# Split of the first input group's load and even/odd folding into two patch ranges, with a shorter tensor-engine warm-up

A Trainium2 kernel in raw Bass, reviewed for correctness before it was run.

## The reference

~~~python
import numpy as np
import jax
import jax.numpy as jnp
def _softmax(x, axis=-1):
    return jax.nn.softmax(x, axis=axis)
def _gelu(x):
    return jax.nn.gelu(x, approximate=True)
def _silu(x):
    return jax.nn.silu(x)
def _sigmoid(x):
    return jax.nn.sigmoid(x)
def _layernorm(x, axis=-1, eps=1e-05):
    m = jnp.mean(x, axis=axis, keepdims=True)
    v = jnp.var(x, axis=axis, keepdims=True)
    return (x - m) / jnp.sqrt(v + eps)
def _scatter_add(tgt, idx, src, axis=0):
    return tgt.at[idx].add(src)
def _segment_sum(src, seg, n):
    return jax.ops.segment_sum(src, seg, n)
kernel_name = 'mk_audio_tower_d1_tok_audfeat512_r4_853c15'
def setup_inputs(seed: int=0):
    np.random.seed(seed)
    _w = jnp.asarray
    def _rec_inputs():
        import jax
        import jax.numpy as jnp
        _rk = jax.random.key(seed)
        x = -0.000124254 + 0.999853 * jax.random.normal(jax.random.fold_in(_rk, 1), (8, 64, 1000), jnp.float32)
        return x
    x = _rec_inputs()
    def _L0_tok_setup():
        import jax, jax.numpy as jnp
        import numpy as np
        key = jax.random.key(seed)
        k_x, k_w1, k_w2 = jax.random.split(key, 3)
        P = 200
        in_f = 2 * (P // 2 + 1)
        hid = 4 * in_f
        D = 128
        x = jax.random.normal(k_x, (128, 64, 1000), dtype=jnp.float32)
        W1 = jax.random.normal(k_w1, (in_f, hid), dtype=jnp.float32) * (1.0 / np.sqrt(in_f))
        b1 = jnp.zeros((hid,), dtype=jnp.float32)
        W2 = jax.random.normal(k_w2, (hid, D), dtype=jnp.float32) * (1.0 / np.sqrt(hid))
        b2 = jnp.zeros((D,), dtype=jnp.float32)
        return {'x': x, 'W1': W1, 'b1': b1, 'W2': W2, 'b2': b2, 'patch_size': P}
    _L0_tok_all = _L0_tok_setup()
    _L0_tok_in = {k: v for k, v in _L0_tok_all.items() if k in ('W1', 'b1', 'W2', 'b2')}
    del _L0_tok_all
    def _L0_attn_setup():
        import jax, jax.numpy as jnp
        import numpy as np
        D_MODEL, D_STATE, BATCH, SEQ = (128, 32, 8, 1024)
        def _hippo(n):
            i = np.arange(n)[:, None].astype(np.float64)
            j = np.arange(n)[None, :].astype(np.float64)
            P = np.where(i > j, np.sqrt(2 * i + 1) * np.sqrt(2 * j + 1), 0.0)
            P = P + np.diag(np.arange(1, n + 1).astype(np.float64))
            return (-P).astype(np.float32)
        def _reference_tuple_inner(x, A, B, C, D, log_dt, W_out, b_out):
            n = A.shape[0]
            dt = jnp.mean(jnp.clip(jnp.exp(log_dt), 0.0001, 1.0))
            I = jnp.eye(n, dtype=x.dtype)
            inv_term = jnp.linalg.inv(I - 0.5 * dt * A)
            A_bar = (I + 0.5 * dt * A) @ inv_term
            B_bar = dt * (inv_term @ B)
            uB = jnp.einsum('bsd,nd->bsn', x, B_bar)
            s0 = jnp.zeros((x.shape[0], n), dtype=x.dtype)
            def step(state, ub_t):
                state = jnp.tanh(state @ A_bar.T + ub_t)
                return (state, state)
            final_state, states = jax.lax.scan(step, s0, jnp.swapaxes(uB, 0, 1))
            states = jnp.swapaxes(states, 0, 1)
            y = jnp.einsum('bsn,dn->bsd', states, C) + x * D
            y = y @ W_out.T + b_out
            return (y, final_state)
        key = jax.random.key(seed)
        k0, k1, k2, k3 = jax.random.split(key, 4)
        x = jax.random.normal(k0, (BATCH, SEQ, D_MODEL), dtype=jnp.float32)
        A = jnp.asarray(_hippo(D_STATE))
        B = jax.random.normal(k1, (D_STATE, D_MODEL), dtype=jnp.float32) / np.float32(np.sqrt(D_MODEL))
        C = jax.random.normal(k2, (D_MODEL, D_STATE), dtype=jnp.float32) / np.float32(np.sqrt(D_STATE))
        D = jnp.ones((D_MODEL,), dtype=jnp.float32)
        log_dt = jnp.zeros((D_MODEL,), dtype=jnp.float32)
        W_out = jax.random.normal(k3, (D_MODEL, D_MODEL), dtype=jnp.float32) / np.float32(np.sqrt(D_MODEL))
        b_out = jnp.zeros((D_MODEL,), dtype=jnp.float32)
        return {'x': x, 'A': A, 'B': B, 'C': C, 'D': D, 'log_dt': log_dt, 'W_out': W_out, 'b_out': b_out}
    _L0_attn_all = _L0_attn_setup()
    _L0_attn_in = {k: v for k, v in _L0_attn_all.items() if k in ('A', 'B', 'C', 'D', 'log_dt', 'W_out', 'b_out')}
    del _L0_attn_all
    def _L0_ffn_setup():
        import jax, jax.numpy as jnp
        import numpy as np
        B, T, D, H = (64, 128, 128, 256)
        def _linear_params(key, out_dim, in_dim):
            kw, kb = jax.random.split(key)
            bound = 1.0 / np.sqrt(in_dim)
            W = jax.random.uniform(kw, (out_dim, in_dim), jnp.float32, -bound, bound)
            b = jax.random.uniform(kb, (out_dim,), jnp.float32, -bound, bound)
            return (W, b)
        key = jax.random.key(seed)
        ks = jax.random.split(key, 8)
        x = jax.random.normal(ks[0], (B, T, D), jnp.float32)
        Wuz, buz = _linear_params(ks[1], H, D)
        Wwz, bwz = _linear_params(ks[2], H, H)
        Wur, bur = _linear_params(ks[3], H, D)
        Wwr, bwr = _linear_params(ks[4], H, H)
        Wu, bu = _linear_params(ks[5], H, D)
        Ww, bw = _linear_params(ks[6], H, H)
        Wo, bo = _linear_params(ks[7], D, H)
        return dict(x=x, Wuz=Wuz, buz=buz, Wwz=Wwz, bwz=bwz, Wur=Wur, bur=bur, Wwr=Wwr, bwr=bwr, Wu=Wu, bu=bu, Ww=Ww, bw=bw, Wo=Wo, bo=bo)
    _L0_ffn_all = _L0_ffn_setup()
    _L0_ffn_in = {k: v for k, v in _L0_ffn_all.items() if k in ('Wuz', 'buz', 'Wwz', 'bwz', 'Wur', 'bur', 'Wwr', 'bwr', 'Wu', 'bu', 'Ww', 'bw', 'Wo', 'bo')}
    del _L0_ffn_all
    return {'x': x, 'L0_tok_W1': _L0_tok_in['W1'], 'L0_tok_b1': _L0_tok_in['b1'], 'L0_tok_W2': _L0_tok_in['W2'], 'L0_tok_b2': _L0_tok_in['b2'], 'L0_attn_A': _L0_attn_in['A'], 'L0_attn_B': _L0_attn_in['B'], 'L0_attn_C': _L0_attn_in['C'], 'L0_attn_D': _L0_attn_in['D'], 'L0_attn_log_dt': _L0_attn_in['log_dt'], 'L0_attn_W_out': _L0_attn_in['W_out'], 'L0_attn_b_out': _L0_attn_in['b_out'], 'L0_ffn_Wuz': _L0_ffn_in['Wuz'], 'L0_ffn_buz': _L0_ffn_in['buz'], 'L0_ffn_Wwz': _L0_ffn_in['Wwz'], 'L0_ffn_bwz': _L0_ffn_in['bwz'], 'L0_ffn_Wur': _L0_ffn_in['Wur'], 'L0_ffn_bur': _L0_ffn_in['bur'], 'L0_ffn_Wwr': _L0_ffn_in['Wwr'], 'L0_ffn_bwr': _L0_ffn_in['bwr'], 'L0_ffn_Wu': _L0_ffn_in['Wu'], 'L0_ffn_bu': _L0_ffn_in['bu'], 'L0_ffn_Ww': _L0_ffn_in['Ww'], 'L0_ffn_bw': _L0_ffn_in['bw'], 'L0_ffn_Wo': _L0_ffn_in['Wo'], 'L0_ffn_bo': _L0_ffn_in['bo']}
def reference(x, L0_tok_W1, L0_tok_b1, L0_tok_W2, L0_tok_b2, L0_attn_A, L0_attn_B, L0_attn_C, L0_attn_D, L0_attn_log_dt, L0_attn_W_out, L0_attn_b_out, L0_ffn_Wuz, L0_ffn_buz, L0_ffn_Wwz, L0_ffn_bwz, L0_ffn_Wur, L0_ffn_bur, L0_ffn_Wwr, L0_ffn_bwr, L0_ffn_Wu, L0_ffn_bu, L0_ffn_Ww, L0_ffn_bw, L0_ffn_Wo, L0_ffn_bo):
    import jax
    import jax.numpy as jnp
    def _L0_tok_ref(x, W1, b1, W2, b2, patch_size):
        import jax, jax.numpy as jnp
        import numpy as np
        B, C, T = x.shape
        S = T // patch_size
        xp = x.reshape(B, C, S, patch_size)
        fr = jnp.fft.rfft(xp, axis=-1)
        feats = jnp.concatenate([jnp.abs(fr), jnp.angle(fr)], axis=-1)
        h = jax.nn.gelu(feats @ W1 + b1, approximate=False)
        out = h @ W2 + b2
        return out.reshape(B, C * S, -1)
    def _L0_attn_ref(x, A, B, C, D, log_dt, W_out, b_out):
        import jax, jax.numpy as jnp
        import numpy as np
        D_MODEL, D_STATE, BATCH, SEQ = (128, 32, 8, 1024)
        def _hippo(n):
            i = np.arange(n)[:, None].astype(np.float64)
            j = np.arange(n)[None, :].astype(np.float64)
            P = np.where(i > j, np.sqrt(2 * i + 1) * np.sqrt(2 * j + 1), 0.0)
            P = P + np.diag(np.arange(1, n + 1).astype(np.float64))
            return (-P).astype(np.float32)
        def _reference_tuple_inner(x, A, B, C, D, log_dt, W_out, b_out):
            n = A.shape[0]
            dt = jnp.mean(jnp.clip(jnp.exp(log_dt), 0.0001, 1.0))
            I = jnp.eye(n, dtype=x.dtype)
            inv_term = jnp.linalg.inv(I - 0.5 * dt * A)
            A_bar = (I + 0.5 * dt * A) @ inv_term
            B_bar = dt * (inv_term @ B)
            uB = jnp.einsum('bsd,nd->bsn', x, B_bar)
            s0 = jnp.zeros((x.shape[0], n), dtype=x.dtype)
            def step(state, ub_t):
                state = jnp.tanh(state @ A_bar.T + ub_t)
                return (state, state)
            final_state, states = jax.lax.scan(step, s0, jnp.swapaxes(uB, 0, 1))
            states = jnp.swapaxes(states, 0, 1)
            y = jnp.einsum('bsn,dn->bsd', states, C) + x * D
            y = y @ W_out.T + b_out
            return (y, final_state)
        return _reference_tuple_inner(x, A, B, C, D, log_dt, W_out, b_out)[0]
    def _L0_ffn_ref(x, Wuz, buz, Wwz, bwz, Wur, bur, Wwr, bwr, Wu, bu, Ww, bw, Wo, bo):
        import jax, jax.numpy as jnp
        import numpy as np
        B, T, D, H = (64, 128, 128, 256)
        def _linear_params(key, out_dim, in_dim):
            kw, kb = jax.random.split(key)
            bound = 1.0 / np.sqrt(in_dim)
            W = jax.random.uniform(kw, (out_dim, in_dim), jnp.float32, -bound, bound)
            b = jax.random.uniform(kb, (out_dim,), jnp.float32, -bound, bound)
            return (W, b)
        b_, t_, _ = x.shape
        h_dim = Wwz.shape[0]
        xz = (jnp.einsum('btd,hd->bth', x, Wuz) + buz).transpose(1, 0, 2)
        xr = (jnp.einsum('btd,hd->bth', x, Wur) + bur).transpose(1, 0, 2)
        xc = (jnp.einsum('btd,hd->bth', x, Wu) + bu).transpose(1, 0, 2)
        def step(h, inp):
            xz_t, xr_t, xc_t = inp
            z = jax.nn.sigmoid(xz_t + h @ Wwz.T + bwz)
            r = jax.nn.sigmoid(xr_t + h @ Wwr.T + bwr)
            c = jnp.tanh(xc_t + h * r @ Ww.T + bw)
            h_new = z * h + (1.0 - z) * c
            return (h_new, h_new)
        h0 = jnp.zeros((b_, h_dim), x.dtype)
        _, hs = jax.lax.scan(step, h0, (xz, xr, xc))
        out = jax.nn.sigmoid(jnp.einsum('tbh,dh->btd', hs, Wo) + bo)
        return out
    h = _L0_tok_ref(x, L0_tok_W1, L0_tok_b1, L0_tok_W2, L0_tok_b2, 200)
    h = h + _L0_attn_ref(_layernorm(h, axis=-1), L0_attn_A, L0_attn_B, L0_attn_C, L0_attn_D, L0_attn_log_dt, L0_attn_W_out, L0_attn_b_out)
    h = h + _L0_ffn_ref(_layernorm(h, axis=-1), L0_ffn_Wuz, L0_ffn_buz, L0_ffn_Wwz, L0_ffn_bwz, L0_ffn_Wur, L0_ffn_bur, L0_ffn_Wwr, L0_ffn_bwr, L0_ffn_Wu, L0_ffn_bu, L0_ffn_Ww, L0_ffn_bw, L0_ffn_Wo, L0_ffn_bo)
    return h
_drawn_inputs = setup_inputs
def setup_inputs(seed=0):
    import zlib
    import numpy as np
    out = dict(_drawn_inputs(seed))
    spreads = {'L0_tok_b1': (0.0, 0.726),
     'L0_tok_b2': (0.0, 0.488),
     'L0_attn_D': (1.0, 0.547),
     'L0_attn_log_dt': (0.0, 2.0),
     'L0_attn_b_out': (0.0, 0.527)}
    factors = {'L0_ffn_Wuz': 8.0,
     'L0_ffn_buz': 66.03,
     'L0_ffn_Wwz': 8.0,
     'L0_ffn_bwz': 73.316,
     'L0_ffn_Wur': 8.0,
     'L0_ffn_bur': 63.63,
     'L0_ffn_Wwr': 8.0,
     'L0_ffn_bwr': 78.077,
     'L0_ffn_Wu': 5.63,
     'L0_ffn_bu': 23.399,
     'L0_ffn_Ww': 8.0,
     'L0_ffn_bw': 24.05,
     'L0_ffn_Wo': 5.757,
     'L0_ffn_bo': 61.43}
    for name, (base, spread) in spreads.items():
        noise = np.random.default_rng([zlib.crc32(name.encode()), seed]).standard_normal(out[name].shape)
        drawn = base * np.exp(spread * noise) if base else spread * noise
        out[name] = jnp.asarray(drawn.astype(out[name].dtype))
    for name, factor in factors.items():
        out[name] = (out[name] * factor).astype(out[name].dtype)
    return out
~~~

## The kernel before

This version passed the check below.

Parts that the change does not touch are left out, as marked.

~~~python
from contextlib import ExitStack
import concourse.bass as bass
from concourse import mybir
ALU = mybir.AluOpType
ACT = mybir.ActivationFunctionType
F32 = mybir.dt.float32
BF16 = mybir.dt.bfloat16
F16 = mybir.dt.float16
U32 = mybir.dt.uint32
AX = mybir.AxisListType.X
PI = 3.141592653589793
TINY = 1e-30
TINY_POWER = 1e-34
EPS = 1e-5
NEWTON = 40
WARM = 47
BUSY = 6
EARLY = 6
XT_PIECE, SKIP_PIECE = 4, 6
SQRT_PIECE, ATAN_PIECE = 4, 2
SCAN_FROM = 5, 0
BAR_AT = 4, 5
WEIGHTS_AT = {(5, 0): 0, (5, 1): 1, (5, 4): 2, (5, 5): 3, (5, 6): 4}
WEIGHT_BANKS = (1, 2, 1, 2, 1)
W_SCALE = 2.0 ** 8
H_SCALE = 2.0 ** 14
A_SCALE = 2.0 ** 4
S_SCALE = A_SCALE * H_SCALE
G_SCALE = W_SCALE * H_SCALE
W_CLAMP = 60000.0
OUT_AT, NORM_AT, TRANSPOSE_AT, LOGIT_AT, GATES_AT = 2, 4, 5, 6, 7
RESULT_AT = 8
SEED_AT = 1
GATE_BANKS = 3, 1, 4, 5
X2_AT, BITS_AT, SEEDS_AT, INPUTS_AT = 4, 4, (4, 5), 6
SPECTRA_LATE = 1
W1_ROWS = 96
LAST_ROWS_AT = 2
LATE = 3
LATE_FREE = 0, 1, 4, 6, 13
LATE_ACT = {0: 0, 1: 2, 4: 4, 6: 8, 13: 14}
LATE_DVE = {1: (3, 5, 7, 9), 4: (5, 7, 9, 11), 13: (14, 15, 19, 21)}
def audio_tower(nc, x, W1, b1, W2, b2, A, Bm, C, D, log_dt, W_out, b_out,
                Wuz, buz, Wwz, bwz, Wur, bur, Wwr, bwr, Wu, bu, Ww, bw, Wo, bo, dft, out):
    NB, NC, LEN = x.shape
    KP = dft.shape[0]
    PATCH = 2 * KP
    NS = LEN // PATCH
    NF = PATCH // 2 + 1
    T = NC * NS
    NT = T * NB
    HID = W1.shape[1]
    DM = W2.shape[1]
    N = A.shape[0]
    H = Wwz.shape[0]
    KH = H // 128
    CH = 16
    CT = CH * NB
    NCH = T // CH
    MC = -(-HID // 128)
    ML = HID - 128 * (MC - 1)
    NP = 4
    CP = NC // NP
    PT = CP * NS * NB
    QS = (-(-PT // CT) + 1) // 2, (PT // CT) // 2
    NG = 2 * NP - 1
    GM = QS[0] * CT
    HS = 0, GM, PT
    KEPT = NCH - LATE
    S0 = -(-NS // 2)
    NCOPY = 128 // N
    SF = 2 * CH
    assert CT == 128 and DM == 128 and KH == 2 and CP * NB == 128 and PT % CT == 0 and GM <= 512 and H == 256 and N == 32
    with ExitStack() as ctx:
        def sb(name, shape, dt=F32):
            return ctx.enter_context(nc.sbuf_tensor(name, shape, dt))
        def sem(name):
            return ctx.enter_context(nc.semaphore(name))
        x_sb = sb("x_sb", [128, NP, LEN])
        cos_sb = sb("cos_sb", [KP + 1, NF])
        sin_sb = sb("sin_sb", [KP - 1, NF])
        even = sb("even", [128, NP, NS, KP + 1])
        odd = sb("odd", [128, NP, NS, KP - 1])
        ident = sb("ident", [128, 128])
        ident_bf = sb("ident_bf", [128, 128], BF16)
        evenT = sb("evenT", [KP + 1, PT])
        oddT = sb("oddT", [KP - 1, PT])
        magT = sb("magT", [NF, NT])
        angT = sb("angT", [NF, NT])
# ... lines 90 to 125 left out
        WDT = sb("WDT", [128, DM])
        C_sb = sb("C_sb", [DM, N])
        WCT = sb("WCT", [128, DM])
        Dcol = sb("Dcol", [DM, 1])
        A_sb = sb("A_sb", [N, N])
        AT = sb("AT", [N, N])
# ... lines 132 to 143 left out
        DY = sb("DY", [128, 128])
# ... lines 145 to 170 left out
        SW = KH * NB
# ... lines 172 to 186 left out
        ps = ctx.enter_context(nc.psum_tensor("ps", [128, 8, 512], F32))
        def bank(i, p=128, w=512):
            return ps[0:p, i, 0:w]
        def ps_patT(k, g, h):
            return bank(k + (4 if (g, h) == (0, 1) else 0), KP - 1 if k else KP + 1)
        def ps_re(g, h):
            return bank(6 if (g, h) == (0, 1) else 2, NF, HS[h + 1] - HS[h])
        def ps_im(g, h):
            return bank(7 if (g, h) == (0, 1) else 3, NF, HS[h + 1] - HS[h])
        ps_hid = [bank(4), bank(5)]
        ps_out, ps_row = bank(6), bank(7)
# ... lines 198 to 200 left out
        def gate_columns(g, c):
            return ps_c[c % 2] if g == 2 else ps_rz[g][:, c % 2]
        ps_s = bank(0, 128, 2 * CT).rearrange("p (q k b) -> p q k b", q=2, k=CH)
        ps_a = bank(1, 128, 128)
        ps_p = bank(2, 128, CT)
        ps_o = bank(7, 128, DM)
        x_in = [sem(f"x_in{g}") for g in range(NP)]
        dft_in = sem("dft_in")
        parts_done = [sem(f"parts_done{g}") for g in range(NP)]
        w1_in = sem("w1_in")
        w2_in = sem("w2_in")
# ... lines 212 to 310 left out
        def patches(h):
            s0, s1 = (0, S0) if h == 0 else (S0, NS)
            return s0, s1, slice(128 * s0, 128 * s1)
        def group(n):
            if n >= NG:
# ... lines 316 to 319 left out
        def out_bank(n):
            return ps_out if n < NG else ps_out_late
        def row_bank(n):
            return ps_row if n < NG else ps_row_late
        def late_items():
            items = []
            for d in range(LATE):
                ups = [("up", NG + d, m, half) for m in range(MC) for half in range(2)]
                rows = [("transpose", NG + d - 1, 0, 0)] if d else []
                rest = [("skip", NG + d - 1, 0, 0)] if d else []
                items += ups[0:4] + rows + ups[4:6] + rest + ups[6:]
                items += [("down", NG + d, m, 0) for m in range(MC)]
# ... lines 332 to 337 left out
        LATE_AT = late_items()
        LATE_GELU, LATE_COPY, LATE_RESIDUAL, LATE_ROWS = {}, {}, {}, {}
# ... lines 340 to 349 left out
        def msize(m):
            return 128 if m < MC - 1 else ML
        def gate_cols(m):
            return slice(m * NB, (m + 1) * NB)
        HALVES = 2 * NEWTON
        def blocked(n, m, slot):
            if slot == 1 and n % 2 and (n > 3 or m < MC - 2):
                return True
            if n in (2, 4) and slot and m in (XT_PIECE, SKIP_PIECE):
                return True
            if n in (2, 4) and (m, slot) == (SQRT_PIECE + 2, 0):
                return True
            if (n, m, slot) in ((0, 0, 0), (1, 0, 0), (0, SQRT_PIECE + 2, 1), (2, SQRT_PIECE + 1, 1), (4, SQRT_PIECE + 1, 1)):
                return True
            return n in (1, 3, 5) and (m, slot) in ((ATAN_PIECE + 1, 2), (ATAN_PIECE + 2, 0))
        SLOTS, taken = {}, EARLY
        SCANS, scanned = {}, 0
        for n in range(NG):
            for m in range(MC):
                for slot in range(3):
                    if blocked(n, m, slot):
                        continue
                    if taken < HALVES:
                        SLOTS[n, m, slot] = taken
                        taken += 1
                    if (n, m) >= SCAN_FROM and scanned < 2 * CH:
                        SCANS[n, m, slot] = scanned
                        scanned += 1
        assert taken == HALVES and scanned == 2 * CH and max(SLOTS) < BAR_AT + (2,), (taken, scanned, max(SLOTS))
        def newton_bank(i):
            at = [key[0] for key, j in SLOTS.items() if j == i]
            b = 3 if i < EARLY else 2 if at[0] % 2 else 7
            return bank(b, 128, N), bank(b, 128, 2 * N)
        OUT_T = out.rearrange("b t d -> t b d")
        def split_weights(eng, ops, g):
            src, rest, done = wT[:, g, :], wres[:, g, :], wp_done[g]
            part = [w.rearrange("p k h -> p (k h)") for w in (w_first[:, g], w_rest[:, 0, g], w_rest[:, 1, g])]
            eng.wait_ge(wT_done, g + 1)
            ops.tensor_scalar(part[0], src, W_CLAMP, -W_CLAMP, ALU.min, ALU.max).then_inc(done, 1)
            eng.wait_ge(done, 1)
            ops.tensor_tensor(rest, src, part[0], ALU.subtract).then_inc(done, 1)
            eng.wait_ge(done, 2)
            ops.tensor_copy(part[1], rest).then_inc(done, 1)
            eng.wait_ge(done, 3)
            ops.tensor_tensor(part[2], rest, part[1], ALU.subtract).then_inc(done, 1)
        def patch_columns(tile, h):
            s0, s1, _ = patches(h)
            return tile.rearrange("p (c s b) -> p s b c", s=NS, b=NB)[:, s0:s1]
        def psum_columns(tile, h):
            s0, s1, cols = patches(h)
            return tile[:, 0:cols.stop - cols.start].rearrange("p (s b c) -> p s b c", b=NB, c=CP)
        def even_odd(eng, ops, g):
            xs = x_sb[:, g, :].rearrange("p (s n) -> p s n", s=NS)
            eng.wait_ge(x_in[g], 16)
            ops.tensor_copy(even[:, g, :, 0:KP + 1:KP], xs[:, :, 0:KP + 1:KP])
            ops.tensor_tensor(even[:, g, :, 1:KP], xs[:, :, 1:KP], xs[:, :, 2 * KP - 1:KP:-1], ALU.add)
            return ops.tensor_tensor(odd[:, g], xs[:, :, 1:KP], xs[:, :, 2 * KP - 1:KP:-1],
                                     ALU.subtract).then_inc(parts_done[g], 1)
        def scan(v, dst):
            return v.tensor_tensor_scan(out=dst, data0=coef[:].rearrange("p s i -> p (s i)"),
                                        data1=addend[:].rearrange("p s i -> p (s i)"), initial=0.0,
                                        op0=ALU.mult, op1=ALU.add)
        block = ctx.enter_context(nc.Block())
        @block.sync
        def _(sp):
            def load(g):
                sp.dma_start(x_sb[:, g, :], x[:, CP * g:CP * (g + 1), :]).then_inc(x_in[g], 16)
            load(0)
            sp.dma_start(cos_sb[0:KP], dft[:, 0, 0, :]).then_inc(dft_in, 16)
            sp.dma_start(cos_sb[KP:KP + 1], dft[0:1, 1, 0, :]).then_inc(dft_in, 16)
            sp.dma_start(sin_sb[:], dft[1:KP, 0, 1, :]).then_inc(dft_in, 16)
            load(1)
            sp.dma_start(B_sb[:], Bm).then_inc(ssm_in, 16)
            sp.dma_start(C_sb[:], C).then_inc(ssm_in, 16)
            sp.dma_start(Dcol[:], D.rearrange("(d a) -> d a", a=1)).then_inc(ssm_in, 16)
            sp.dma_start(Wout_sb[:], W_out).then_inc(ssm_in, 16)
            for i, v in enumerate((b2, b_out, bo)):
                sp.dma_start(vec_rows[:, i, :], v.rearrange("(a d) -> a d", a=1)).then_inc(ssm_in, 16)
            for p0, p1 in ((0, W1_ROWS), (W1_ROWS, NF)):
                sp.dma_start(W1_sb[p0:p1], W1.rearrange("(k p) h -> p k h", p=NF)[p0:p1]).then_inc(w1_in, 16)
            sp.dma_start(W2_sb[:, 0:MC - 1, :],
                         W2[0:128 * (MC - 1), :].rearrange("(m p) d -> p m d", p=128)).then_inc(w2_in, 16)
            sp.dma_start(W2_sb[0:ML, MC - 1, :], W2[128 * (MC - 1):HID, :]).then_inc(w2_in, 16)
            for g in range(2, NP):
                load(g)
            for g, (w, u) in enumerate(((Wwr, Wur), (Wwz, Wuz), (Ww, Wu))):
                sp.dma_start(wnat[:, g, :, :], w.rearrange("(m p) k -> p m k", p=128)).then_inc(gru_in, 16)
                sp.dma_start(wunat[:, g, :, :], u.rearrange("(m p) k -> p m k", p=128)).then_inc(gru_in, 16)
            sp.dma_start(wonat[:], Wo).then_inc(gru_in, 16)
            def store(c):
                sp.wait_ge(res_done, c + 1)
                sp.dma_start(OUT_T[bass.ds(c * CH, CH)], res[:]).then_inc(out_dma, 16)
            for c in range(NCH):
                store(c)
            sp.wait_ge(out_dma, 16 * NCH)
        @block.gpsimd
        def _(pool):
            pool.memset(ident[:], 0.0).then_inc(su_pool, 1)
            pool.memset(bias_rows[:], 0.0).then_inc(su_pool, 1)
            pool.wait_ge(su_pool, 2)
            pool.affine_select(out=ident[:], in_=ident[:], compare_op=ALU.not_equal, fill=1.0, base=0,
                               pattern=[[-1, 128]], channel_multiplier=1).then_inc(consts, 1)
            pool.memset(ones_row[:], 1.0).then_inc(consts, 1)
            pool.memset(ones_sq[:], 1.0).then_inc(consts, 1)
            pool.memset(expo_ln[:], -0.5).then_inc(consts, 1)
            for z in (Xn[:], DY[:], step_w[:], AbarT[:].rearrange("p c n -> p (c n)"),
                      states[:].rearrange("p q t -> p (q t)")):
                pool.memset(z, 0.0).then_inc(consts, 1)
            pool.memset(coef[:].rearrange("p a n -> p (a n)"), 0.0).then_inc(consts, 1)
            pool.memset(addend[:].rearrange("p a n -> p (a n)"), 0.0).then_inc(consts, 1)
            pool.memset(hseq[:].rearrange("p a b n -> p (a b n)"), 0.0).then_inc(consts, 1)
            pool.memset(h_hi[:].rearrange("p a n -> p (a n)"), 0.0).then_inc(consts, 1)
            pool.memset(h_lo[:], 0.0).then_inc(consts, 1)
            pool.memset(zeros[:], 0.0).then_inc(consts, 1)
            pool.memset(WCT[:], 0.0).then_inc(consts, 1)
            pool.wait_ge(consts, 1)
            pool.tensor_copy(ident_bf[:], ident[:]).then_inc(bf_ident, 1)
            pool.tensor_copy(eye[:], ident[:, 0:N]).then_inc(bf_ident, 1)
            pool.wait_ge(consts, 16)
            pool.tensor_copy(Xn[0:N, :], ident[0:N, 0:N]).then_inc(bf_ident, 1)
            pool.tensor_scalar(step_w[0:N, 0:N], ident[0:N, 0:N], 2.0, None, ALU.mult).then_inc(bf_ident, 1)
            pool.tensor_scalar(eye_s[:], ident[0:N, 0:N], S_SCALE, None, ALU.mult).then_inc(bf_ident, 1)
            for i in range(NCOPY):
                pool.tensor_copy(copies[:, i, :], ident[:, 0:N]).then_inc(bf_ident, 1)
# ... lines 474 to 481 left out
            def tok_head(n):
                nq = group(n)[1]
                pool.wait_ge(mv_done, n + 1)
                pool.tensor_scalar(var_eps[:, 0:nq], mv[:, 0:nq, 1], EPS, None, ALU.add).then_inc(ve_done, 1)
                pool.wait_ge(ve_done, n + 1)
                pool.tensor_tensor(rstd[:, 0:nq], var_eps[:, 0:nq], expo_ln[:, 0:nq], ALU.pow).then_inc(rstd_done, 1)
# ... lines 488 to 490 left out
                for q in range(nq):
                    last = pool.tensor_tensor(h1b[:, q, :], h1[:, q, :], bout_bc[:], ALU.add)
                last.then_inc(h1b_done, 1)
            def post(c):
                pool.wait_ge(mv2_done, c + 1)
                pool.sem_inc(pool_passed, 1)
                pool.tensor_scalar(vare2[:], mv2[:, 1:2], EPS, None, ALU.add).then_inc(ve2_done, 1)
                pool.wait_ge(ve2_done, c + 1)
                pool.tensor_tensor(rstd2[:], vare2[:], expo_ln[:, 0:1], ALU.pow).then_inc(rstd2_done, 1)
                pool.tensor_scalar(hres[:, bass.ds(c * DM, DM)], h2[:], 0.5, None, ALU.add).then_inc(h2_stored, 1)
            def copy_states(c, half):
                s0 = half * (CH // 2)
                pool.wait_ge(h_lo_done, CH * c + s0 + CH // 2)
                pool.wait_ge(h_full, CH * c + s0 + CH // 2)
                pool.sem_inc(pool_passed, 1)
                pool.tensor_copy(hchunk[:, :, s0:s0 + CH // 2].rearrange("p k t b -> p t k b"),
                                 hseq[:, s0:s0 + CH // 2, :, 1].rearrange("p t (k b) -> p t k b", k=KH)
                                 ).then_inc(hchunk_done, 1)
            def body(c, first, last):
# ... lines 510 to 522 left out
            pool.wait_ge(ang_done, 2)
            even_odd(pool, pool, 2)
            pool.wait_ge(su_act, 5)
            for n in range(1, NG):
# ... lines 527 to 529 left out
                if n == 2:
                    even_odd(pool, pool, 3)
                if n == NG - 2:
                    split_weights(pool, pool, 0)
# ... lines 534 to 540 left out
        def _(act):
# ... lines 542 to 572 left out
            def newton(i):
                ps_nt, ps_nx = newton_bank(i)
                if i % 2 == 0:
                    act.wait_ge(nt_psum, i // 2 + 1)
                    a.activation(DY[0:N, 0:N], ps_nt[0:N, :], ACT.Copy).then_inc(dn_done, 1)
                else:
                    act.wait_ge(nx_psum, i // 2 + 1)
                    a.activation(Xn[N:2 * N, :], ps_nx[N:2 * N, 0:N], ACT.Copy).then_inc(xy_done, 1)
# ... lines 581 to 623 left out
            def copy_weights(i):
                act.wait_ge(su_pe, 4 + i)
                if i < 3:
                    a.activation(wT[:, i, :], bank(WEIGHT_BANKS[i]), ACT.Copy,
                                 scale=W_SCALE * (0.5 if i == 2 else 1.0)).then_inc(wT_done, 1)
                elif i == 3:
                    a.activation(WuT[:, 0:4, :].rearrange("p a d -> p (a d)"), bank(WEIGHT_BANKS[3]), ACT.Copy,
                                 scale=G_SCALE).then_inc(wT_done, 1)
                else:
                    b = WEIGHT_BANKS[4]
                    a.activation(WuT[:, 4:6, :].rearrange("p a d -> p (a d)"), ps[:, b, 0:256], ACT.Copy,
# ... lines 635 to 660 left out
            for n in range(NG):
                nt = group(n)[1] * CT
                g = n // 2 + 1
                for m in range(MC):
# ... lines 665 to 682 left out
                    if n % 2 == 0 and g < NP:
                        late = SPECTRA_LATE if n == 0 else 0
                        if m == 1 + late:
                            abs_re(g, 0)
# ... lines 687 to 759 left out
        def _(dve):
            v = nc.vector
            def copy_patches(g, h):
                dve.wait_ge(patT_psum, 2 * g + h + 1)
                if g and h == 0:
                    dve.wait_ge(spec_psum, 2 * g)
                v.tensor_scalar(patch_columns(oddT[:], h), psum_columns(ps_patT(1, g, h), h), 0.0, None,
                                ALU.add).then_inc(patT1_copied, 1)
            def read_im(g, h):
                dve.wait_ge(spec_psum, 2 * g + h + 1)
                v.tensor_scalar(half_of(imag[:, g, :], h), ps_im(g, h), 0.0, None, ALU.add).then_inc(im_read, 1)
            def read_re(g, h):
                dve.wait_ge(absre_done, 2 * g + h + 1)
                v.tensor_scalar(half_of(neghalf[:, g, :], h), ps_re(g, h), 0.0, PI, ALU.is_lt,
                                ALU.mult).then_inc(re_read, 1)
            def read_spectra(g, h):
                read_im(g, h)
                read_re(g, h)
            def add_power(g, h):
                dve.wait_ge(re2_im2, 4 * g + 2 * h + 2)
                v.scalar_tensor_tensor(out=half_of(power, h), in0=half_of(re2, h), scalar=TINY_POWER,
                                       in1=half_of(im2, h), op0=ALU.max, op1=ALU.add).then_inc(power_done, 1)
            def denominator(g, h):
                dve.wait_ge(mag_done, 2 * g + h + 1)
                v.scalar_tensor_tensor(out=half_of(denom, h), in0=half_of(absre, h), scalar=TINY,
                                       in1=half_of(tile(magT, g), h), op0=ALU.max,
                                       op1=ALU.add).then_inc(den_done, 1)
            def invert(g, h):
                dve.wait_ge(den_done, 2 * g + h + 1)
                v.reciprocal(half_of(rdenom, h), half_of(denom, h)).then_inc(rden_done, 1)
            def sign(g):
                dve.wait_ge(absim_done, 2 * g + 2)
                v.tensor_scalar(imag[:, g, :].bitcast(U32), imag[:, g, :].bitcast(U32), 0x80000000, None,
                                ALU.bitwise_and).then_inc(sign_done, 1)
            def tangent(g, h):
                x = half_of(absim[:, g, :], h)
                dve.wait_ge(rden_done, 2 * g + h + 1)
                dve.wait_ge(absim_done, 2 * g + h + 1)
                v.tensor_tensor(x, x, half_of(rdenom, h), ALU.mult).then_inc(tang_done, 1)
            def angle(g, h):
                dve.wait_ge(atan_done, 2 * g + h + 1)
                v.scalar_tensor_tensor(out=half_of(neghalf[:, g, :], h), in0=half_of(absim[:, g, :], h), scalar=2.0,
                                       in1=half_of(neghalf[:, g, :], h), op0=ALU.mult,
                                       op1=ALU.subtract).then_inc(fold_done, 1)
                dve.wait_ge(sign_done, g + 1)
                dve.wait_ge(fold_done, 2 * g + h + 1)
                v.scalar_tensor_tensor(
                    out=half_of(tile(angT, g), h).bitcast(U32), in0=half_of(neghalf[:, g, :], h).bitcast(U32),
                    scalar=0x7fffffff, in1=half_of(imag[:, g, :], h).bitcast(U32),
                    op0=ALU.bitwise_and, op1=ALU.bitwise_or).then_inc(ang_done, 1)
            even_odd(dve, v, 0)
            dve.wait_ge(su_act, 1)
            v.tensor_scalar(dtrow[:], dtrow[:], 1e-4, 1.0, ALU.max, ALU.min).then_inc(su_dve, 1)
            dve.wait_ge(su_dve, 1)
            v.reduce_sum(dtsum[:], dtrow[:], AX).then_inc(su_dve, 1)
            for h in range(2):
                copy_patches(0, h)
            dve.wait_ge(a_in, 16)
            v.transpose(AT[:], A_sb[:]).then_inc(su_dve, 1)
            dve.wait_ge(su_act, 2)
            v.tensor_scalar(negdt[:], dtcol[:], -0.5, None, ALU.mult).then_inc(su_dve, 1)
            dve.wait_ge(su_dve, 4)
            dve.wait_ge(bf_ident, 3)
            dve.wait_ge(consts, 16)
            for i, src in enumerate((AT, A_sb)):
                v.scalar_tensor_tensor(out=Mt[:, i, :], in0=src[:], scalar=negdt[0:N, :], in1=eye[0:N, :],
                                       op0=ALU.mult, op1=ALU.add).then_inc(su_dve, 1)
            dve.wait_ge(su_dve, 6)
            v.tensor_tensor(sq[:], Mt[:, 0, :], Mt[:, 0, :], ALU.mult).then_inc(su_dve, 1)
            v.tensor_scalar(step_w[N:2 * N, 0:N], Mt[:, 0, :], -1.0, None, ALU.mult).then_inc(su_dve, 1)
            dve.wait_ge(su_dve, 8)
            v.reduce_sum(sqsum[:], sq[:], AX).then_inc(su_dve, 1)
            even_odd(dve, v, 1)
            read_spectra(0, 0)
            dve.wait_ge(sq_psum, 1)
            v.reciprocal(scale0[:], bank(5)[0:N, 0:1]).then_inc(su_dve, 1)
            dve.wait_ge(su_dve, 10)
            v.tensor_scalar(Xn[N:2 * N, :], Mt[:, 0, :], scale0[:, 0:1], None, ALU.mult)
            v.tensor_scalar(DY[0:N, N:2 * N], Mt[:, 1, :], scale0[:, 0:1], None, ALU.mult).then_inc(su_dve, 1)
            add_power(0, 0)
            read_im(0, 1)
            denominator(0, 0)
            read_re(0, 1)
            add_power(0, 1)
            invert(0, 0)
            denominator(0, 1)
            tangent(0, 0)
            invert(0, 1)
            tangent(0, 1)
            sign(0)
            angle(0, 0)
            copy_patches(1, 0)
            angle(0, 1)
            copy_patches(1, 1)
            dve.wait_ge(su_act, 3)
            v.tensor_scalar(WDT[:], WoutT[:], Dcol[:, 0:1], None, ALU.mult).then_inc(su_dve, 1)
            dve.wait_ge(su_act, 6)
            v.tensor_tensor(bsum[:], biasT[:, MC:MC + 3 * KH], biasT[:, MC + 3 * KH:MC + 6 * KH],
                            ALU.add).then_inc(su_dve, 1)
            dve.wait_ge(su_dve, 13)
            v.tensor_scalar(gbias[:], bsum[:], G_SCALE, None, ALU.mult).then_inc(su_dve, 1)
            def residual(n):
                t0, nq = group(n)
                dve.wait_ge(y0_psum, n + 1)
                dve.wait_ge(h1b_done, n + 1)
                v.tensor_tensor(hres[:, t0:t0 + nq * DM], row_bank(n)[:, 0:nq * DM],
                                h1b[:, 0:nq, :].rearrange("p q d -> p (q d)"), ALU.add).then_inc(y0_read, 1)
            def add_rows(n):
                nq = group(n)[1]
# ... lines 869 to 872 left out
                for q in range(nq):
                    last = v.tensor_tensor(h1[:, q, :], out_bank(n)[:, q * DM:(q + 1) * DM], b2_bc[:], ALU.add)
                last.then_inc(out_read, 1)
            def row_stats(n):
# ... lines 877 to 894 left out
            def post_h2(c, first):
                dve.wait_ge(p_psum, c + 1)
                if not first:
                    dve.wait_ge(h2_stored, c)
                v.tensor_tensor(h2[:], ps_p, hres[:, bass.ds(c * DM, DM)], ALU.add).then_inc(h2_done, 1)
            def post_stats(c):
                dve.wait_ge(h2_done, c + 1)
# ... lines 902 to 920 left out
            def stack_transition():
# ... lines 922 to 924 left out
                dve.wait_ge(ast_done, 1)
                v.tensor_scalar(a_stack[:], a_clamped[:], 1.0 / H_SCALE, None, ALU.mult).then_inc(ast_done, 1)
                dve.wait_ge(ast_done, 2)
                v.scalar_tensor_tensor(out=a_rest[:], in0=ps_a, scalar=1.0 / H_SCALE, in1=a_stack[:],
# ... lines 929 to 981 left out
            def body(c, first, last):
                for j in range(CH):
# ... lines 984 to 986 left out
                    v.scalar_tensor_tensor(out=rh_hi[:], in0=tanh_r[:], scalar=1.0, in1=h_prev,
                                           op0=ALU.add, op1=ALU.mult).then_inc(rh_hi_done, 1)
                    v.scalar_tensor_tensor(out=rh[:], in0=tanh_r[:], scalar=1.0, in1=h_prev,
                                           op0=ALU.add, op1=ALU.mult).then_inc(rh_full, 1)
                    dve.wait_ge(rh_full, t + 1)
                    v.tensor_tensor(rh_lo[:], rh[:], rh_hi[:], ALU.subtract).then_inc(rh_lo_done, 1)
                    dve.wait_ge(z_done, t + 1)
                    v.tensor_scalar(zgate[:], tanh_z[:], 0.5, 0.5, ALU.mult, ALU.add).then_inc(zg_done, 1)
                    v.tensor_scalar(coef[:, :, 1], tanh_z[:], -0.5 * H_SCALE, 0.5 * H_SCALE, ALU.mult,
                                    ALU.add).then_inc(zh_done, 1)
                    dve.wait_ge(zg_done, t + 1)
                    v.tensor_tensor(addend[:, :, 1], zgate[:], h_prev, ALU.mult).then_inc(zh_done, 1)
# ... lines 999 to 1007 left out
                    v.tensor_tensor(h_lo[:], hseq[:, j, :, 1], h_hi[:, :, 1],
                                    ALU.subtract).then_inc(h_lo_done, 1)
                    if c + 2 < NCH and j < CH - 1 and (c + 2, j + 1) != (NCH - 1, CH - 1):
                        ssm_low(c + 2, j + 1)
                    if c + 3 < NCH and j == CH - 1:
                        ssm_low(c + 3, 0)
                    if first and j == 0:
                        moments(NG - 1)
                    if first and j == LAST_ROWS_AT - 1:
                        norm(NG - 1)
                    if first and j == LAST_ROWS_AT + 3:
                        residual(NG - 1)
                    if not last and j == 0:
                        post_h2(c + 1, False)
                    if not last and j == 1:
                        post_stats(c + 1)
                    if not last and j == 2:
                        post_aggr(c + 1)
                    if not last and j == NORM_AT:
                        post_norm(c + 1)
                    if not first and j == LOGIT_AT:
                        dve.wait_ge(o_psum, c)
                        v.tensor_tensor(logit[:], ps_o, bo_bc[:], ALU.add).then_inc(logit_done, 1)
                    if not first and j == RESULT_AT:
                        result(c - 1)
                    if t in LATE_ROWS:
                        n, stage = LATE_ROWS[t]
                        (add_rows, row_stats, row_aggr, norm)[stage](n)
                    if t in LATE_RESIDUAL:
                        residual(LATE_RESIDUAL[t])
            def result(c):
                dve.wait_ge(tanho_done, c + 1)
                dve.wait_ge(h2_stored, c + 1)
                if c:
                    dve.wait_ge(out_dma, 16 * c)
                v.scalar_tensor_tensor(out=res[:], in0=tanh_o[:], scalar=0.5, in1=hres[:, bass.ds(c * DM, DM)],
                                       op0=ALU.mult, op1=ALU.add).then_inc(res_done, 1)
            body(0, True, False)
            for c in range(1, NCH - 1):
                body(c, False, False)
            body(NCH - 1, False, True)
            dve.wait_ge(o_psum, NCH)
            v.tensor_tensor(logit[:], ps_o, bo_bc[:], ALU.add).then_inc(logit_done, 1)
            result(NCH - 1)
        @block.tensor
        def _(pe):
            mm, tr = nc.tensor.matmul, nc.tensor.transpose
            def transposes(g, h):
                s0, s1, cols = patches(h)
                if h == 0:
                    pe.wait_ge(parts_done[g], 1)
                if 2 * g + h > 1:
                    pe.wait_ge(patT0_copied, 2 * g + h)
                    pe.wait_ge(patT1_copied, 2 * g + h)
                for k, part in enumerate((even, odd)):
                    for sg in range(s0, s1):
                        last = tr(ps_patT(k, g, h)[:, (sg - s0) * 128:(sg - s0 + 1) * 128],
                                  part[:, g, sg, :], ident[:])
                last.then_inc(patT_psum, 1)
            def spectra(g, h):
                if h == 0:
                    if g == 0:
                        pe.wait_ge(dft_in, 48)
                    pe.wait_ge(patT0_copied, 2 * g + 2)
                    pe.wait_ge(patT1_copied, 2 * g + 2)
                if 2 * g + h > 1:
                    pe.wait_ge(re_read, 2 * g + h)
                    pe.wait_ge(im_read, 2 * g + h)
                for dst, table, part in ((ps_re(g, h), cos_sb, evenT), (ps_im(g, h), sin_sb, oddT)):
                    last = mm(dst, table[:], part[:, HS[h]:HS[h + 1]], start=True, stop=True)
                last.then_inc(spec_psum, 1)
            def up(n, m, half):
                t0, nq = group(n)
                p = MC * n + m
                k = msize(m)
                feats = (magT, angT)[half]
                last = mm(ps_hid[p % 2][0:k, 0:nq * CT], W1_sb[:, half, m * 128:m * 128 + k],
                          feats[:, t0:t0 + nq * CT], start=half == 0, stop=half == 1)
                if half == 1:
                    last.then_inc(hid_psum, 1)
            def wait_newton(i):
                if i % 2:
                    pe.wait_ge(xy_done, i + 1)
                else:
                    pe.wait_ge(dn_done, i // 2 + 1)
            def newton(i):
                ps_nt, ps_nx = newton_bank(i)
                if i:
                    wait_newton(i - 1)
                if i % 2 == 0:
                    mm(ps_nt, step_w[:], Xn[:], start=True, stop=True).then_inc(nt_psum, 1)
                else:
                    mm(ps_nx, DY[:], DY[:, 0:2 * N], start=True, stop=True).then_inc(nx_psum, 1)
            def busy(count, b):
                for _ in range(count):
                    tr(bank(b)[:, 0:128], ident[:], ident[:])
            pe.wait_ge(consts, 1)
            busy(WARM, 6)
            transposes(0, 0)
            transposes(0, 1)
# ... lines 1108 to 1146 left out
            def ssm_step(c, k, first=False):
                k0 = (k - 1) % CH
                if CH * c + k <= SF:
                    if not first:
                        pe.wait_ge(s_done, CH * c + k)
                    weights, state = AbarT[:].rearrange("p c n -> p (c n)"), states[:, (c if k else c - 1) % 2, k0 * NB:(k0 + 1) * NB]
                else:
                    pe.wait_ge(slo_done, CH * c + k - SF)
                    weights, state = a_stack[:], s_stack[:]
# ... lines 1156 to 1175 left out
            def transpose_weights(i):
# ... lines 1177 to 1189 left out
                elif i == 3:
                    for u in range(4):
                        last = tr(bank(b)[:, u * 128:(u + 1) * 128], wunat[:, u // 2, u % 2, :], ident[:])
                else:
                    for u in range(4, 6):
                        tr(bank(b)[:, (u - 4) * 128:(u - 3) * 128], wunat[:, u // 2, u % 2, :], ident[:])
# ... lines 1196 to 1275 left out
            def late_item(kind, n, m, half):
# ... lines 1277 to 1280 left out
                elif kind == "transpose":
                    if n < NG + LATE - 1:
                        pe.wait_ge(gelu_done, MC * (n + 1) + 2)
                    transpose_x(n)
                else:
                    if n < NG + LATE - 1:
                        pe.wait_ge(gelu_done, MC * (n + 1) + 3)
                    skip(n)
            for n in range(NG):
# ... lines 1290 to 1292 left out
                for m in range(MC):
                    if n or m > 1:
                        up(n, m, 0)
                    if shared and m == XT_PIECE + 1:
# ... lines 1297 to 1325 left out
                    if n % 2 == 1 and g + 1 < NP and m in (3, 5):
                        transposes(g + 1, (m - 3) // 2)
                    if (n, m + 1) in WEIGHTS_AT or (m == MC - 1 and (n + 1, 0) in WEIGHTS_AT):
                        transpose_weights(WEIGHTS_AT[(n, m + 1) if m < MC - 1 else (n + 1, 0)])
                    serial(n, m, 1)
                    if m:
# ... lines 1332 to 1423 left out
_INS = ["x", "L0_tok_W1", "L0_tok_b1", "L0_tok_W2", "L0_tok_b2", "L0_attn_A", "L0_attn_B", "L0_attn_C",
# ... lines 1425 to 1427 left out
_PATCH = 200
def _dft_table():
    import numpy as np
    n = np.arange(_PATCH)[:, None]
    f = np.arange(_PATCH // 2 + 1)[None, :]
    k = (n * f) % _PATCH
    cos = np.cos(2 * np.pi * k / _PATCH)
# ... lines 1435 to 1438 left out
def kernel(**inputs):
# ... lines 1440 to 1448 left out
    for name, a in arrays.items():
        args.append(nc.dram_tensor(name, a.shape, _mybir.dt.from_np(a.dtype), kind="ExternalInput").ap())
    b, c, n = inputs["x"].shape
    shape = (b, c * (n // _PATCH), inputs["L0_tok_W2"].shape[1])
    args.append(nc.dram_tensor("out_0", shape, _mybir.dt.float32, kind="ExternalOutput").ap())
# ... lines 1454 to 1457 left out
~~~

## The change

The change shortens the start of the kernel. The first channel group of `x` is loaded as two DMAs, patches 0 to 2 and patches 3 to 4, and the Vector engine folds each range into its even and odd parts as soon as that range has arrived. The tensor engine can then transpose the first range while the second is still being loaded and folded. Because real work starts earlier, the warm-up run of dummy transposes is cut from 47 to 36.

~~~diff
--- before.py
+++ after.py
@@ -12,9 +12,9 @@
 TINY = 1e-30
 TINY_POWER = 1e-34
 EPS = 1e-5
 NEWTON = 40
-WARM = 47
+WARM = 36
 BUSY = 6
 EARLY = 6
 XT_PIECE, SKIP_PIECE = 4, 6
 SQRT_PIECE, ATAN_PIECE = 4, 2
@@ -397,14 +397,15 @@
             return tile.rearrange("p (c s b) -> p s b c", s=NS, b=NB)[:, s0:s1]
         def psum_columns(tile, h):
             s0, s1, cols = patches(h)
             return tile[:, 0:cols.stop - cols.start].rearrange("p (s b c) -> p s b c", b=NB, c=CP)
-        def even_odd(eng, ops, g):
-            xs = x_sb[:, g, :].rearrange("p (s n) -> p s n", s=NS)
-            eng.wait_ge(x_in[g], 16)
-            ops.tensor_copy(even[:, g, :, 0:KP + 1:KP], xs[:, :, 0:KP + 1:KP])
-            ops.tensor_tensor(even[:, g, :, 1:KP], xs[:, :, 1:KP], xs[:, :, 2 * KP - 1:KP:-1], ALU.add)
-            return ops.tensor_tensor(odd[:, g], xs[:, :, 1:KP], xs[:, :, 2 * KP - 1:KP:-1],
+        def even_odd(eng, ops, g, part=None):
+            s0, s1 = (0, NS) if part is None else ((0, S0), (S0, NS))[part]
+            xs = x_sb[:, g, :].rearrange("p (s n) -> p s n", s=NS)[:, s0:s1]
+            eng.wait_ge(x_in[g], 32 if part else 16)
+            ops.tensor_copy(even[:, g, s0:s1, 0:KP + 1:KP], xs[:, :, 0:KP + 1:KP])
+            ops.tensor_tensor(even[:, g, s0:s1, 1:KP], xs[:, :, 1:KP], xs[:, :, 2 * KP - 1:KP:-1], ALU.add)
+            return ops.tensor_tensor(odd[:, g, s0:s1], xs[:, :, 1:KP], xs[:, :, 2 * KP - 1:KP:-1],
                                      ALU.subtract).then_inc(parts_done[g], 1)
         def scan(v, dst):
             return v.tensor_tensor_scan(out=dst, data0=coef[:].rearrange("p s i -> p (s i)"),
                                         data1=addend[:].rearrange("p s i -> p (s i)"), initial=0.0,
@@ -413,9 +414,11 @@
         @block.sync
         def _(sp):
             def load(g):
                 sp.dma_start(x_sb[:, g, :], x[:, CP * g:CP * (g + 1), :]).then_inc(x_in[g], 16)
-            load(0)
+            for s0, s1 in ((0, S0), (S0, NS)):
+                sp.dma_start(x_sb[:, 0, s0 * PATCH:s1 * PATCH],
+                             x[:, 0:CP, s0 * PATCH:s1 * PATCH]).then_inc(x_in[0], 16)
             sp.dma_start(cos_sb[0:KP], dft[:, 0, 0, :]).then_inc(dft_in, 16)
             sp.dma_start(cos_sb[KP:KP + 1], dft[0:1, 1, 0, :]).then_inc(dft_in, 16)
             sp.dma_start(sin_sb[:], dft[1:KP, 0, 1, :]).then_inc(dft_in, 16)
             load(1)
@@ -806,9 +809,10 @@
                 v.scalar_tensor_tensor(
                     out=half_of(tile(angT, g), h).bitcast(U32), in0=half_of(neghalf[:, g, :], h).bitcast(U32),
                     scalar=0x7fffffff, in1=half_of(imag[:, g, :], h).bitcast(U32),
                     op0=ALU.bitwise_and, op1=ALU.bitwise_or).then_inc(ang_done, 1)
-            even_odd(dve, v, 0)
+            even_odd(dve, v, 0, 0)
+            even_odd(dve, v, 0, 1)
             dve.wait_ge(su_act, 1)
             v.tensor_scalar(dtrow[:], dtrow[:], 1e-4, 1.0, ALU.max, ALU.min).then_inc(su_dve, 1)
             dve.wait_ge(su_dve, 1)
             v.reduce_sum(dtsum[:], dtrow[:], AX).then_inc(su_dve, 1)
@@ -1053,10 +1057,10 @@
         def _(pe):
             mm, tr = nc.tensor.matmul, nc.tensor.transpose
             def transposes(g, h):
                 s0, s1, cols = patches(h)
-                if h == 0:
-                    pe.wait_ge(parts_done[g], 1)
+                if h == 0 or g == 0:
+                    pe.wait_ge(parts_done[g], h + 1)
                 if 2 * g + h > 1:
                     pe.wait_ge(patT0_copied, 2 * g + h)
                     pe.wait_ge(patT1_copied, 2 * g + h)
                 for k, part in enumerate((even, odd)):
~~~

## The check

The check is the build for the chip, then a run in the instruction-level simulator with its race detector on. The run must end, and the outputs must be finite and agree with the reference within bounds. The ways it can end:

A. it passes
B. a data race: two accesses to the same memory (SBUF, PSUM or DRAM) that nothing orders, a PSUM bank conflict among them
C. a semaphore race: a wait that different increments can meet, or an increment or clear that is not ordered with a wait and can change what the wait sees
D. deadlock or hang: instructions wait on each other for ever, whether the build finds the cycle, the simulator stops, or the run times out
E. NaN or inf turns up in an output or on the way
F. wrong values: finite, but they differ from the reference by more than the check allows
G. a read of memory that was never written or still holds another tile's data, or an access out of bounds
H. the build refuses the kernel: no space, an operand or instruction that the hardware rules do not allow, or a check of the builder such as low-precision accumulation
I. the chip stops the program with an error

## The review, before the run

Sizes: LEN = 1000, PATCH = 200, KP = 100, NS = 5, S0 = 3, NP = 4, CP = 16. The two ranges are columns 0:600 and 600:1000 of `x_sb[:, 0]`.

**`x_in[0]`: least trust.** Two DMAs are issued back to back on the sync queue, both with `.then_inc(x_in[0], 16)`. Nothing waits between them, so both are in flight together. The Vector engine runs `eng.wait_ge(x_in[g], 32 if part else 16)`, which is 16 for part 0 and 32 for part 1.

The wait for 32 is sound, since 32 is the sum of both DMAs. The wait for 16 is not tied to the first DMA. The second DMA's 16, or a mixture of increments from both, meets it equally well. The next instruction, `ops.tensor_copy(even[:, g, s0:s1, 0:KP + 1:KP], xs[...])`, reads columns that only the first DMA writes.

Sharing the sync queue does not repair this. The Trainium skill's page on DMA bandwidth and descriptors says completion is not FIFO per issuing engine. It warns that two in-flight DMAs sharing one semaphore let the early wait pass before the first has landed.

The numbers make it worse. The source is `x[:, 0:CP, ...]`, shape [8, 16, 600], with a slowest dimension of 8. By the same page's rule, if the pattern is carried as written, at most 8 engines are used. The sequencer then posts 16 − 8 = 8 at once for each DMA. Two DMAs give 8 + 8 = 16 with no data landed.

The earlier version had one DMA per `x_in[g]`, so 16 was the full count there. The other shared counter whose wait is shown, `dft_in`, waits for its full 48. `out_dma` has one store in flight: `result(c)` waits for `16 * c` before `res` is rewritten, and the next store waits on `res_done`.

A detector that asks which increments can meet a wait has two candidates here. It stays quiet only if it treats DMAs of one queue as ordered in completion.

**`parts_done[0]`: safe.** Both increments come from the Vector engine in program order. PE waits `h + 1`, so 1 for patches 0 to 2 and 2 for patches 3 to 4. For g ≥ 1 the producer still increments once, and PE waits for 1 only at h = 0. Each increment sits on the last of three operations, as before.

**`even` and `odd`: safe.** While PE transposes `even[:, 0, 0:3]`, the Vector engine writes `even[:, 0, 3:5]`. The ranges are disjoint and match `patches(h)`, and the same holds for `odd`.

**PSUM: safe.** `transposes(0, 0)` uses banks 0 and 1, and `transposes(0, 1)` uses banks 4 and 5. The warm-up writes bank 6, which PE later writes itself in order. `copy_patches(0, h)` still waits on `patT_psum`, which counts 1 and 2.

**Deadlock: none found.** The loads wait on nothing. Both folds run before the first Vector wait on `su_act`, and PE's new wait for 2 is met by the second fold.

**Shapes: safe.** [128, 600] against [8, 16, 600] has equal element counts. The old load paired [128, 1000] with [8, 16, 1000], and the output store already pairs a 2-D tile with a strided 3-D DRAM view. `xs` is sliced by `s0:s1` after the rearrange, so the patch indices agree. Groups 1 to 3 keep `part=None`, the full range and a wait of 16.

**Coverage and numerics: safe.** 600 + 400 = 1000 columns are loaded, and the folds cover s = 0..4 once. The arithmetic is unchanged. `WARM` only alters how many dummy transposes run.

The open question is only the shared `x_in[0]`. No line orders the first DMA's completion before the second's increments.

Chances: A 0.17, B 0.08, C 0.70, D 0.01, E 0.01, F 0.01, G 0.01, H 0.01, I 0.00.

Forecast: C

## The result

The version failed with a semaphore race.

~~~text
SemaphoreRace: DVE (I-4399) waits for semaphore $100 x_in0 >= 16, which can be met by SP (I-52) (incremented it to 16) and also by SP (I-53) (incremented it to 32): on hardware the wait may pass after either.
~~~

## The repair

A later version passed the same check. Against the failing version:

~~~diff
--- before.py
+++ after.py
@@ -199,18 +199,19 @@
         ps_rz = [bank(b).rearrange("p (q m t b) -> p q m t b", q=2, m=KH, t=CH) for b in GATE_BANKS[0:2]]
         ps_c = [bank(b, 128, KH * CT).rearrange("p (m t b) -> p m t b", m=KH, t=CH) for b in GATE_BANKS[2:4]]
         def gate_columns(g, c):
             return ps_c[c % 2] if g == 2 else ps_rz[g][:, c % 2]
         ps_s = bank(0, 128, 2 * CT).rearrange("p (q k b) -> p q k b", q=2, k=CH)
         ps_a = bank(1, 128, 128)
         ps_p = bank(2, 128, CT)
         ps_o = bank(7, 128, DM)
         x_in = [sem(f"x_in{g}") for g in range(NP)]
+        x_rest = sem("x_rest")
         dft_in = sem("dft_in")
         parts_done = [sem(f"parts_done{g}") for g in range(NP)]
         w1_in = sem("w1_in")
         w2_in = sem("w2_in")
         rows_in = sem("rows_in")
         dt_in = sem("dt_in")
         a_in = sem("a_in")
         ssm_in = sem("ssm_in")
         gru_in = sem("gru_in")
@@ -395,35 +396,34 @@
         def patch_columns(tile, h):
             s0, s1, _ = patches(h)
             return tile.rearrange("p (c s b) -> p s b c", s=NS, b=NB)[:, s0:s1]
         def psum_columns(tile, h):
             s0, s1, cols = patches(h)
             return tile[:, 0:cols.stop - cols.start].rearrange("p (s b c) -> p s b c", b=NB, c=CP)
         def even_odd(eng, ops, g, part=None):
             s0, s1 = (0, NS) if part is None else ((0, S0), (S0, NS))[part]
             xs = x_sb[:, g, :].rearrange("p (s n) -> p s n", s=NS)[:, s0:s1]
-            eng.wait_ge(x_in[g], 32 if part else 16)
+            eng.wait_ge(x_rest if part else x_in[g], 16)
             ops.tensor_copy(even[:, g, s0:s1, 0:KP + 1:KP], xs[:, :, 0:KP + 1:KP])
             ops.tensor_tensor(even[:, g, s0:s1, 1:KP], xs[:, :, 1:KP], xs[:, :, 2 * KP - 1:KP:-1], ALU.add)
             return ops.tensor_tensor(odd[:, g, s0:s1], xs[:, :, 1:KP], xs[:, :, 2 * KP - 1:KP:-1],
                                      ALU.subtract).then_inc(parts_done[g], 1)
         def scan(v, dst):
             return v.tensor_tensor_scan(out=dst, data0=coef[:].rearrange("p s i -> p (s i)"),
                                         data1=addend[:].rearrange("p s i -> p (s i)"), initial=0.0,
                                         op0=ALU.mult, op1=ALU.add)
         block = ctx.enter_context(nc.Block())
         @block.sync
         def _(sp):
             def load(g):
                 sp.dma_start(x_sb[:, g, :], x[:, CP * g:CP * (g + 1), :]).then_inc(x_in[g], 16)
-            for s0, s1 in ((0, S0), (S0, NS)):
-                sp.dma_start(x_sb[:, 0, s0 * PATCH:s1 * PATCH],
-                             x[:, 0:CP, s0 * PATCH:s1 * PATCH]).then_inc(x_in[0], 16)
+            sp.dma_start(x_sb[:, 0, 0:S0 * PATCH], x[:, 0:CP, 0:S0 * PATCH]).then_inc(x_in[0], 16)
+            sp.dma_start(x_sb[:, 0, S0 * PATCH:], x[:, 0:CP, S0 * PATCH:]).then_inc(x_rest, 16)
             sp.dma_start(cos_sb[0:KP], dft[:, 0, 0, :]).then_inc(dft_in, 16)
             sp.dma_start(cos_sb[KP:KP + 1], dft[0:1, 1, 0, :]).then_inc(dft_in, 16)
             sp.dma_start(sin_sb[:], dft[1:KP, 0, 1, :]).then_inc(dft_in, 16)
             load(1)
             sp.dma_start(B_sb[:], Bm).then_inc(ssm_in, 16)
             sp.dma_start(C_sb[:], C).then_inc(ssm_in, 16)
             sp.dma_start(Dcol[:], D.rearrange("(d a) -> d a", a=1)).then_inc(ssm_in, 16)
             sp.dma_start(Wout_sb[:], W_out).then_inc(ssm_in, 16)
             for i, v in enumerate((b2, b_out, bo)):
~~~

## Which parts matter

Each of these was run through the same check:

- only the part of the repair at lines 208 to 208 (from `dft_in = sem("dft_in")`) of the failing version: failed with a semaphore race, as before
- the repair without its part at lines 404 to 404 (from `eng.wait_ge(x_in[g], 32 if part else 16)`) of the failing version: deadlocked ("DeadlockException: Deadlock detected! / simulate(): machine quiescent with 46 timeline(s) still parked — deadlock: /   core 0 I-10912: parked on DeviceAcquire { device: Engine { engine: PE, component: WAIT_STAGE }, role: OTHER, parts: DeviceParts { mask: 65535, mode: 0 } }")
- the repair without its part at lines 418 to 420 (from `for s0, s1 in ((0, S0), (S0, NS)):`) of the failing version: failed with a semaphore race, as before

## Why

**The fault.** The change splits the first group's load into two DMAs. The loop `for s0, s1 in ((0, S0), (S0, NS)):` issues both on the sync queue, and each ends with `.then_inc(x_in[0], 16)`. Nothing waits between them, so both are in flight together.

The first fold, `even_odd(dve, v, 0, 0)`, evaluates `eng.wait_ge(x_in[g], 32 if part else 16)` as a wait for 16. It then reads patches 0 to 2 of `x_sb[:, 0]`, which only the first DMA writes. The second fold waits for 32, the sum of both DMAs, and that wait is sound.

The wait for 16 asks for a count, not for a particular DMA. Either DMA raises `x_in[0]` by 16, so either alone could meet it. In the simulated order the first DMA brought the semaphore to 16 and the second to 32. The message names those two increments as SP I-52 and SP I-53, and a DVE wait on `x_in0 >= 16`. In the code shown, that is the wait of part 0. In the kernel before the change, one DMA per `x_in[g]` made 16 that DMA's full count.

**The repair.** It declares `x_rest = sem("x_rest")` and moves the second DMA onto it. The wait becomes `eng.wait_ge(x_rest if part else x_in[g], 16)`. Each semaphore now counts one DMA, and each fold waits for the full count of the DMA that writes what it reads. This cures the fault and does not merely silence the check, because the wait can no longer pass on the wrong DMA's increments.

**The runs of parts.**

- The declaration alone fails with the same race, since both DMAs still raise `x_in[0]`.
- The repair without the new sync lines also fails with the race. The second fold then waits on `x_rest`, which no line shown raises, yet the report is still the race. Part 0's wait still has two candidates.
- The repair without the new wait line deadlocks. On the sync queue the first DMA raises `x_in[0]` to 16, and no later line shown raises it. On the Vector engine part 0's wait for 16 passes, then part 1 waits for 32, which never comes. On PE, `transposes(0, 1)` stands after `transposes(0, 0)` and waits for `parts_done[0]` to reach 2. Only part 1's fold could raise it to that.

So the moved increment and the changed wait are both needed. The declaration is needed because both use its name; a run without it is not shown.

**Lines with no part in it.** `WARM = 36`, the slicing by `s0:s1` in `even_odd` and `pe.wait_ge(parts_done[g], h + 1)` are untouched by the repair, and the later version passed with them.

**Not settled.** The check stopped at the race, so the failing version's output values are not shown. The deadlock message names PE I-10912, but the evidence does not tie that number to a source line.

## On a chip

It would probably do harm on a chip: the first fold could read columns of `x_sb` that have not landed and pass stale data into the transform. This rests on the Trainium skill's page on DMA bandwidth and descriptors, which reports stale partitions on trn2 when two DMAs in flight share one semaphore. By that page's rule for k, a source carried with a slowest dimension of 8 runs on at most 8 engines, so two such DMAs could post 8 + 8 = 16 before any data lands; no chip run of this kernel is shown.

## The review in hindsight

The review named the cause and chose the right letter. The deciding step was to treat the two waits on `x_in[0]` differently: "The wait for 32 is sound, since 32 is the sum of both DMAs. The wait for 16 is not tied to the first DMA."

It then closed the usual escape, that one queue keeps its DMAs in completion order, with the skill page's rule. It gave 0.17 to a pass and noted that the detector would stay quiet only if it took that order for granted; the tool's words "on hardware the wait may pass after either" answer that.

It also separated the sound counters by the same test: `dft_in` waits for its full 48, and `out_dma` has one store in flight. `parts_done[0]` is raised twice by one engine in program order, and the later version passed with that counter unchanged. No real flaw shows in the argument.

## What to carry to other kernels

When one DMA is split into pieces so that a consumer can start early, give each piece in flight its own semaphore and wait for that piece's full 16. A partial count on a shared semaphore can be met by any mixture of the pieces, and issuing them on one queue does not order their completion. A wait for the sum of all pieces leaves no such choice, provided that nothing else raises the semaphore; check that. Move the increment and its wait together: here, moving the increment without the wait deadlocked, and moving the wait without the increment left the race.
